# A change to a kernel

A Trainium2 kernel in raw Bass. Each change is traced through the code before it is run; then its result is given, and at the end why.

## The inputs

From the reference program:

~~~python
kernel_name = 'mk_flamingo_gated_d2_seqx_r8_606c4e'
~~~

The reference program's inputs, by name, type and shape:

~~~text
x: float32 [128, 64, 128]
ctx_1024: float32 [128, 64, 128]
mask_1x1xSxS2_ff0: float32 [1, 1, 64, 64]
mask_BxS2_bk1: bool [128, 64]
g_xattn: float32 [2]
g_ffn: float32 [2]
L0_xattn_Wq: float32 [128, 128]
L0_xattn_bq: float32 [128]
L0_xattn_Wk: float32 [128, 128]
L0_xattn_bk: float32 [128]
L0_xattn_Wv: float32 [128, 128]
L0_xattn_bv: float32 [128]
L0_xattn_Wo: float32 [128, 128]
L0_xattn_bo: float32 [128]
L0_ffn_router_w: float32 [8, 128]
L0_ffn_w_fc: float32 [8, 128, 512]
L0_ffn_b_fc: float32 [8, 512]
L0_ffn_w_proj: float32 [8, 512, 128]
L0_ffn_b_proj: float32 [8, 128]
L1_xattn_Wq: float32 [128, 128]
L1_xattn_bq: float32 [128]
L1_xattn_Wk: float32 [128, 128]
L1_xattn_bk: float32 [128]
L1_xattn_Wv: float32 [128, 128]
L1_xattn_bv: float32 [128]
L1_ffn_W1: float32 [512, 128]
L1_ffn_b1: float32 [512]
L1_ffn_W2: float32 [128, 512]
L1_ffn_b2: float32 [128]
~~~

## The kernel

This version passes the check below. Parts that the changes do not touch are left out, as marked.

~~~python
from contextlib import ExitStack
import concourse.bass as bass
from concourse import mybir
ALU = mybir.AluOpType
ACT = mybir.ActivationFunctionType
AX_X = mybir.AxisListType.X
F32 = mybir.dt.float32
F32R = mybir.dt.float32r
BF16 = mybir.dt.bfloat16
U8 = mybir.dt.uint8
U32 = mybir.dt.uint32
P = 128
BATCH, SEQ, DM = 128, 64, 128
NTOK = BATCH * SEQ
TILES = NTOK // P
QUAD = 4
SUPERS = TILES // QUAD
ST = QUAD * P
HEADS, DH = 16, 8
GROUPS = HEADS // 2
VW = 9
VB = 2 * GROUPS * VW
FMAX = 3.4028234663852886e38
LN_EPS = 1e-5
BANDS = 4
RT = ST
EXPERTS = 8
REGION = NTOK + RT
ETILES = (2 * NTOK + EXPERTS * (RT - 1)) // RT
RW = DM + 4
SPARE = ETILES - 2 * NTOK // RT
PADDED = EXPERTS + SPARE
MAGIC = 12582912.0
HID = 512
CHUNKS = HID // P
CT = 2 * QUAD
NCH = TILES // CT
# ... lines 38 to 44 stand in the diff
    mean, rstd = g["mean"], g["rstd"]
    tokens_to, weights_to, ball, tables, ends = (g[n] for n in ("tokens_to", "weights_to", "ball", "tables", "ends"))
    wq, wk, wv, wo, bv, bo = (sb(f"a_{n}", [P, DM], F32) for n in ("wq", "wk", "wv", "wo", "bv", "bo"))
    bq, bk = (sb(f"a_{n}", [P, 1], F32) for n in ("bq", "bk"))
    mask = sb("a_mask", [P, SEQ], F32)
    ctx_in = sb("a_ctx_in", [P, CTX_RING, QUAD, DM], F32)
    diff1, var1, nmr = (sb(f"a_{n}", [P, TILES], F32) for n in ("diff1", "var1", "nmr"))
    xn = sb("a_xn", [P, 2, QUAD, DM], F32)
    xn_t = sb("a_xn_t", [P, ST], F32)
    ctx_t = sb("a_ctx_t", [P, ST], F32)
    q_t = sb("a_q_t", [P, 2, ST], F32)
    spread = sb("a_spread", [P, 2, QUAD, ST], F32)
    own = sb("a_own", [P, QUAD], F32)
    own_bk = sb("a_own_bk", [P, QUAD], F32)
    vals = [sb(f"a_vals{u}", [P, QUAD, 2, VB], F32) for u in range(2)]
    probs = sb("a_probs", [P, 4, HEADS, SEQ], F32)
    top = sb("a_top", [P, 4, HEADS], F32)
    probs_t = sb("a_probs_t", [P, 2, GROUPS, P], F32)
    rsum = sb("a_rsum", [P, HEADS], F32)
    heads = sb("a_heads", [P, HEADS, DH], F32)
    heads_t = sb("a_heads_t", [P, P], F32)
    bias_hi, bias_mid, bias_row, ones_row = (sb(f"a_{n}", [65, P], BF16) for n in ("bias_hi", "bias_mid", "bias_row", "ones_row"))
    bias_rest = sb("a_bias_rest", [65, P], F32)
    TE = [P, CT, EXPERTS]
    rw = sb("r_rw", [EXPERTS, DM], F32)
    rw_t = sb("r_rw_t", [P, EXPERTS], F32)
    bias_rows = sb("r_bias_rows", [EXPERTS * (CHUNKS + 1), P], F32)
    raw = sb("r_raw", [P, 2, 2, HID], F32)
    parts = sb("r_parts", [P, 2, 4, HID], F32R)
    power = sb("r_power", [P, 2, QUAD], F32)
    mv = sb("r_mv", [P, TILES, 2], F32)
    rstd2, nmr2 = (sb(f"r_{n}", [P, TILES], F32) for n in ("rstd2", "nmr2"))
    rows = sb("r_rows", [P, RING, CT, 2, RW], F32)
    x2_t = sb("r_x2_t", [P, QUAD, P], F32)
    logits, work, order, earlier = (sb(f"r_{n}", TE, F32) for n in ("logits", "work", "order", "earlier"))
    hot = sb("r_hot", [P, 2, CT, EXPERTS], F32)
    chosen = sb("r_chosen", TE, BF16)
    best = sb("r_best", [P, 2, CT], F32)
    pick, diff, ratio, inv = (sb(f"r_{n}", [P, CT], F32) for n in ("pick", "diff", "ratio", "inv"))
    place = sb("r_place", [P, 2, TILES], U32)
    before, ones = (sb(f"r_{n}", [P, P], BF16) for n in ("before", "ones"))
    total, upto, resets = (sb(f"r_{n}", [P, EXPERTS, CT + 1], F32) for n in ("total", "upto", "resets"))
    base, count, ntile, tile_end, skip = (sb(f"r_{n}", [P, EXPERTS], F32)
                                          for n in ("base", "count", "ntile", "tile_end", "skip"))
    tnum, trow, texp, past = (sb(f"r_{n}", [P, ETILES], F32) for n in ("tnum", "trow", "texp", "past"))
    pad = sb("r_pad", [P, EXPERTS, RT // P, RW], F32)
    spare = sb("r_spare", [P, SPARE, RT // P, RW - DM], F32)
    wk1, wv1, bv1 = (sb(f"n_{n}", [P, DM], F32) for n in ("wk1", "wv1", "bv1"))
    bk1 = sb("n_bk1", [P, 1], F32)
    keys1 = sb("n_keys1", [P, 2, ST], F32)
    values1 = sb("n_values1", [P, 2, QUAD, DM], F32)
    ps_s = ctx.enter_context(nc.psum_tensor("a_ps_s", [P, BANDS, 2, QUAD, SEQ], F32))
    ps_pt = [ctx.enter_context(nc.psum_tensor(f"a_ps_pt{j}", [P, 4, P], F32)) for j in range(2)]
    ps_1 = ctx.enter_context(nc.psum_tensor("a_ps_1", [P, QUAD, P], F32))
    ps_o = ctx.enter_context(nc.psum_tensor("a_ps_o", [P, 512], F32))
    x_in = [sem(f"x_in{n}") for n in range(len(ROUNDS))]
    raw_in = [sem(f"r_raw_in{u}") for u in range(2)]
    sent = [sem(f"r_sent{r}") for r in range(RING)]
    loaded = [sem(f"a_loaded{b}") for b in range(CTX_RING)]
    keys_out, values_out = ([sem(f"n_{n}_out{u}") for u in range(2)] for n in ("keys", "values"))
    (gates_in, q_in, k_in, v_in, mask_in, wo_in, ident_step, gates_ready, bq_set, own_set, stats1, step1, var_ready,
     rstd_ready, nmr_ready, vals_set, ones_set, mask_set, bo_set, xn_ready, xt_ps, ct_ps, xt_sb, ct_sb, q_ps,
     k_ps, q_sb, k_sb, v_ps, v_sb, s_ps, s_sb, top_ready, shifted, pt_ps, pt_sb, o_ps, rsum_ready, o_sb, ot_ps, ot_sb,
     y_sb, stats2, bias_step) = (sem("a_" + n) for n in (
         "gates_in", "q_in", "k_in", "v_in", "mask_in", "wo_in", "ident_step", "gates_ready", "bq_set", "own_set", "stats1", "step1",
         "var_ready", "rstd_ready", "nmr_ready", "vals_set", "ones_set", "mask_set", "bo_set", "xn_ready",
         "xt_ps", "ct_ps", "xt_sb", "ct_sb", "q_ps", "k_ps", "q_sb", "k_sb", "v_ps", "v_sb", "s_ps", "s_sb",
         "top_ready", "shifted", "pt_ps", "pt_sb", "o_ps", "rsum_ready", "o_sb", "ot_ps", "ot_sb", "y_sb", "stats2", "bias_step"))
    (rw_in, bias_in, consts, const_step, resets_set, mv_ready, var2_ready, rstd2_ready, nmr2_ready, row_ready, x2t_ps, x2t_sb, l_ps,
     l_sb, small_ps, small_sb, hi_done, lo_done, weights_out, first_pick, second_pick, ratio_ready, cn_ps, placed, gate_set,
     ids, ends_ready, table_step, tables_ready, padded) = (sem("r_" + n) for n in (
         "rw_in", "bias_in", "consts", "const_step", "resets_set", "mv_ready", "var2_ready", "rstd2_ready", "nmr2_ready", "row_ready",
         "x2t_ps", "x2t_sb", "l_ps", "l_sb", "small_ps", "small_sb", "hi_done", "lo_done", "weights_out", "first_pick",
         "second_pick", "ratio_ready", "cn_ps", "placed", "gate_set", "ids", "ends_ready", "table_step", "tables_ready",
         "padded"))
    (kv_in, k1_ps, k1_sb, v1_ps, v1_raw, v1_sb) = (sem("n_" + n) for n in (
        "kv_in", "k1_ps", "k1_sb", "v1_ps", "v1_raw", "v1_sb"))
    FIRST_OPS, SECOND_OPS, PLACE_OPS, GATE_OPS = 5, 8, 7, 4
    CONSTS = 10
    ctx_view = d["ctx_1024"].rearrange("(a b) s c -> (b s) a c", b=2)
    x_view = d["x"].rearrange("(a b) s c -> (b s) a c", b=2)
    STEPS = range(0, SUPERS + 6)
    SCATTER_LAG = 18
    ENDS_AT, TABLES_AT = 75, 76
    turn = ps_o[:, TURN_AT:TURN_AT + P]
    def flat(bank):
# ... lines 131 to 136 stand in the diff
        first = EXPERTS * REGION + n * RT
        for columns, src in ((slice(0, DM), pad[:, 0, :, 0:DM]), (slice(DM, RW), spare[:, n])):
            eng.dma_start(tokens_to[bass.ds(first, RT), columns].rearrange("(p r) w -> p r w", p=P), src)\
                .then_inc(padded, 16)
    def padding_of(eng, e):
        end = eng.value_load(ends[0:1, e:e + 1], min_val=e * REGION, max_val=e * REGION + NTOK)
        eng.dma_start(tokens_to[bass.ds(end, RT), :].rearrange("(p r) w -> p r w", p=P), pad[:, e]).then_inc(padded, 16)
    block = ctx.enter_context(nc.Block())
    @block.sync
    def _(sp):
        def load_x(n):
            first, end = ROUNDS[n]
            sp.dma_start(x_sb[:, first:end, :], x_view[:, first:end, :]).then_inc(x_in[n], 16)
        def load_ctx(n):
            if n > SUPERS:
                return
            if n >= CTX_RING:
                sp.wait_ge(ct_ps, n - CTX_RING + 1)
            at = QUAD * (n % SUPERS)
            sp.dma_start(ctx_in[:, n % CTX_RING], ctx_view[:, at:at + QUAD, :]).then_inc(loaded[n % CTX_RING], 16)
        def store_keys(v):
            at = ST * ((v + 1) % SUPERS)
            sp.wait_ge(k1_sb, v + 1)
            sp.dma_start(g["keys_t"][:, at:at + ST], keys1[:, v % 2]).then_inc(keys_out[v % 2], 16)
        def store_values(v):
            at = QUAD * ((v + 1) % SUPERS)
            sp.wait_ge(v1_sb, v + 1)
            sp.dma_start(g["values"][:, at:at + QUAD, :], values1[:, v % 2]).then_inc(values_out[v % 2], 16)
        load_x(0)
        load_ctx(0)
        load_x(1)
        for dst, src in ((wv[:], d["L0_xattn_Wv"]), (bv[:], d["L0_xattn_bv"].partition_broadcast(P))):
            sp.dma_start(dst, src).then_inc(v_in, 16)
        load_ctx(1)
        for n, name in enumerate(("g_xattn", "g_ffn")):
            sp.dma_start(tg[:, 2 * n:2 * n + 2], d[name].partition_broadcast(P)).then_inc(gates_in, 16)
        for dst, name in ((wv1, "Wv"), (wk1, "Wk")):
            sp.dma_start(dst[:], d["L1_xattn_" + name]).then_inc(kv_in, 16)
        sp.dma_start(bv1[:], d["L1_xattn_bv"].partition_broadcast(P)).then_inc(kv_in, 16)
        sp.dma_start(bk1[:], d["L1_xattn_bk"].rearrange("(p a) -> p a", a=1)).then_inc(kv_in, 16)
        load_x(2)
        for dst, src in ((wo[:], d["L0_xattn_Wo"]), (bo[:], d["L0_xattn_bo"].partition_broadcast(P))):
            sp.dma_start(dst, src).then_inc(wo_in, 16)
        for n in range(2, CTX_RING):
            load_ctx(n)
        sp.dma_start(rw[:], d["L0_ffn_router_w"]).then_inc(rw_in, 16)
        sp.dma_start(bias_rows[0:EXPERTS * CHUNKS, :], d["L0_ffn_b_fc"].rearrange("e (a p) -> (e a) p", p=P))\
            .then_inc(bias_in, 16)
        sp.dma_start(bias_rows[EXPERTS * CHUNKS:, :], d["L0_ffn_b_proj"]).then_inc(bias_in, 16)
        for n in range(3, len(ROUNDS)):
            load_x(n)
        for s in range(0, SUPERS):
            load_ctx(s + CTX_RING)
            e = (s - 3) // 2
            if s % 2 and there(e, EXPERTS):
                sp.wait_ge(lo_done, e + 1)
                if e:
                    sp.wait_ge(weights_out, 16 * e)
                sp.dma_start(weights_to[:, e], parts[:, e % 2].bitcast(F32)).then_inc(weights_out, 16)
            e = s // 2
            if s % 2 == 0:
                if e >= 2:
                    sp.wait_ge(lo_done, e - 1)
                sp.dma_start(raw[:, e % 2, 0], d["L0_ffn_w_fc"][e]).then_inc(raw_in[e % 2], 16)
                sp.dma_start(raw[:, e % 2, 1].rearrange("p (a c) -> p a c", c=DM),
                             d["L0_ffn_w_proj"][e].rearrange("(a p) c -> p a c", p=P)).then_inc(raw_in[e % 2], 16)
            if s == 4:
                sp.wait_ge(consts, CONSTS)
                for n in range(SPARE):
                    spare_padding(sp, n)
            if s:
                store_keys(s - 1)
                store_values(s - 1)
        e = EXPERTS - 1
        sp.wait_ge(lo_done, e + 1)
        sp.wait_ge(weights_out, 16 * e)
        sp.dma_start(weights_to[:, e], parts[:, e % 2].bitcast(F32)).then_inc(weights_out, 16)
        store_keys(SUPERS - 1)
        store_values(SUPERS - 1)
        sp.wait_ge(ends_ready, 1)
# ... lines 217 to 224 left out
    def _(pool):
# ... lines 226 to 234 left out
                column = vals[u][SEQ * r:SEQ * r + SEQ].rearrange("p t b (g w) -> p (t b g) w", w=2 * VW)
                pool.memset(column[:, :, VW * r + DH], 1.0).then_inc(ones_set, 1)
        pool.wait_ge(ones_set, 4)
        pool.memset(power[:, 0], LN_EPS).then_inc(consts, 1)
        pool.memset(power[:, 1], -0.5).then_inc(consts, 1)
        pool.wait_ge(consts, 2)
        def scale(n):
            four = slice(QUAD * n, QUAD * n + QUAD)
            pool.tensor_tensor(rstd[:, four], var1[:, four], power[:, 1], ALU.pow).then_inc(rstd_ready, 1)
        pool.wait_ge(var_ready, 1)
        scale(0)
        pool.wait_ge(mask_in, 32)
        pool.tensor_scalar(mask[:], mask[:], FMAX, None, ALU.mult).then_inc(mask_set, 1)
        pool.wait_ge(var_ready, 2)
        scale(1)
        pool.wait_ge(gates_ready, 1)
        pool.wait_ge(wo_in, 32)
        pool.tensor_scalar(bo[:], bo[:], tg[:, 0:1], None, ALU.mult).then_inc(bo_set, 1)
        pool.tensor_scalar(wo[:], wo[:], tg[:, 0:1], None, ALU.mult).then_inc(bo_set, 1)
        pool.wait_ge(bo_set, 2)
        def bias_parts():
            pool.memset(ones_row[:], 1.0).then_inc(bias_step, 1)
            pool.memset(bias_row[:], 0.0).then_inc(bias_step, 1)
            pool.tensor_copy(bias_hi[:], bo[0:65]).then_inc(bias_step, 1)
            pool.wait_ge(bias_step, 3)
            pool.tensor_tensor(bias_rest[:], bo[0:65], bias_hi[:], ALU.subtract).then_inc(bias_step, 1)
            pool.wait_ge(bias_step, 4)
            pool.tensor_copy(bias_mid[:], bias_rest[:]).then_inc(bias_step, 1)
            pool.wait_ge(bias_step, 5)
            pool.tensor_tensor(bias_rest[:], bias_rest[:], bias_mid[:], ALU.subtract).then_inc(bias_step, 1)
            pool.wait_ge(bias_step, 6)
            pool.tensor_copy(bias_row[0:1], bias_hi[0:1]).then_inc(bias_step, 1)
            pool.wait_ge(bias_step, 7)
            pool.tensor_copy(bias_row[32:33], bias_mid[32:33]).then_inc(bias_step, 1)
            pool.wait_ge(bias_step, 8)
            pool.tensor_copy(bias_row[64:65], bias_rest[64:65]).then_inc(bias_step, 1)
            pool.wait_ge(bias_step, 9)
        def routing_consts(nth):
            if nth == 0:
                pool.memset(before[:], 1.0).then_inc(const_step, 1)
                pool.memset(ones[:], 1.0).then_inc(consts, 1)
                pool.memset(spare[:], 0.0).then_inc(const_step, 1)
            if nth == 1:
                pool.memset(pad[:], 0.0).then_inc(const_step, 1)
                pool.wait_ge(const_step, 3)
                pool.affine_select(out=before[:], in_=before[:], compare_op=ALU.is_gt, fill=0.0, base=0,
                                   pattern=[[1, P]], channel_multiplier=-1).then_inc(consts, 1)
                pool.iota(spare[:, :, :, 0], pattern=[[RT, SPARE], [1, RT // P]], base=2 * NTOK,
                          channel_multiplier=RT // P, allow_small_or_imprecise_dtypes=True).then_inc(consts, 1)
                pool.iota(pad[:, :, :, DM], pattern=[[RT, EXPERTS], [1, RT // P]], base=2 * NTOK + SPARE * RT,
                          channel_multiplier=RT // P, allow_small_or_imprecise_dtypes=True).then_inc(consts, 1)
            if nth == 2:
                pool.iota(order[:], pattern=[[0, CT], [-1, EXPERTS]], base=EXPERTS, channel_multiplier=0,
                          allow_small_or_imprecise_dtypes=True).then_inc(consts, 1)
                pool.iota(tnum[:], pattern=[[1, ETILES]], base=0, channel_multiplier=0,
                          allow_small_or_imprecise_dtypes=True).then_inc(consts, 1)
                pool.iota(base[:], pattern=[[REGION, EXPERTS]], base=0, channel_multiplier=0,
                          allow_small_or_imprecise_dtypes=True).then_inc(consts, 1)
                pool.iota(total[:, :, 0], pattern=[[REGION, EXPERTS]], base=0, channel_multiplier=0,
                          allow_small_or_imprecise_dtypes=True).then_inc(consts, 1)
            if nth == 3:
                every = rows[:].rearrange("p r t k w -> p (r t) k w")
                for k in range(2):
                    pool.iota(every[:, :, k, DM], pattern=[[2 * P, RING * CT]], base=k, channel_multiplier=2,
                              allow_small_or_imprecise_dtypes=True).then_inc(ids, 1)
                    pool.memset(every[:, :, k, DM + 2:RW], 0.0).then_inc(ids, 1)
        for s in STEPS:
            for j in range(QUAD):
                t = s * QUAD + j
                m = s - 2
                if there(t, TILES):
                    pool.wait_ge(top_ready, t + 1)
                    pool.tensor_tensor(probs[:, j], probs[:, j], top[:, j].unsqueeze(2).broadcast_to([P, HEADS, SEQ]),
                                       ALU.subtract).then_inc(shifted, 1)
                if t == TILES + 3 or j == 0 and there(m, SUPERS - 1):
                    m = min(t // QUAD - 2, SUPERS - 1) if j == 0 else SUPERS - 1
                    four = slice(QUAD * m, QUAD * m + QUAD)
                    pool.wait_ge(mv_ready, QUAD * m + QUAD)
                    pool.tensor_tensor(rstd2[:, four], mv[:, four, 1], power[:, 0], ALU.add).then_inc(var2_ready, 1)
                    pool.wait_ge(var2_ready, m + 1)
# ... lines 315 to 327 stand in the diff
                if j == 0 and s % 2 == 0 and RING <= c < NCH:
                    pool.wait_ge(sent[c % RING], rows_sent(c - RING))
                    pool.tensor_scalar(rows[:, c % RING, :, :, DM], rows[:, c % RING, :, :, DM],
                                       2.0 * P * CT * RING, 1.0, ALU.add, ALU.mult).then_inc(ids, 1)
                q = t - SCATTER_LAG
                if there(q, TILES):
                    c = q // CT
                    if q % CT == 0:
                        pool.wait_ge(row_ready, CT * c + CT)
                        pool.wait_ge(placed, PLACE_OPS * c + PLACE_OPS)
                        pool.wait_ge(gate_set, GATE_OPS * c + GATE_OPS)
                        pool.wait_ge(ids, 4 + max(0, c - RING + 1))
                    for k in range(2):
                        pool.indirect_dma_start(
                            tokens_to, bass.IndirectOffsetOnAxis(ap=place[:, k, q:q + 1], axis=0),
                            rows[:, c % RING, q % CT, k, :], None).then_inc(sent[c % RING], 16)
        for c in range(NCH - RING, NCH):
            pool.wait_ge(sent[c % RING], rows_sent(c))
    @block.scalar
    def _(act):
        def spread_keys(n, heads_of):
            for k in heads_of:
                act.activation(spread[:, n % 2, k], flat(ps_1), ACT.Identity,
                               bias=own_bk[:, k:k + 1], scale=own[:, k:k + 1]).then_inc(k_sb, 1)
        def normalise(n, ks):
            act.wait_ge(nmr_ready, n + 1)
            if n >= 2:
                act.wait_ge(xt_ps, n - 1)
            for k in ks:
                t = QUAD * n + k
                act.activation(xn[:, n % 2, k], x_sb[:, t], ACT.Identity, bias=nmr[:, t:t + 1], scale=rstd[:, t:t + 1])\
                    .then_inc(xn_ready, 1)
        def copy_context(n):
            act.wait_ge(ct_ps, n + 1)
            act.activation(ctx_t[:], flat(ps_1), ACT.Copy).then_inc(ct_sb, 1)
        def copy_x(n):
            act.wait_ge(xt_ps, n + 1)
            act.activation(xn_t[:], flat(ps_pt[0]), ACT.Copy).then_inc(xt_sb, 1)
        def queries(n):
            if n >= 2:
                act.wait_ge(s_ps, n * 2 - 2)
            act.wait_ge(q_ps, n + 1)
            act.activation(q_t[:, n % 2], flat(ps_pt[0]), ACT.Identity, bias=bq[:, 0:1], scale=DH ** -0.5)\
                .then_inc(q_sb, 1)
        for dst, src in ((wk[:], d["L0_xattn_Wk"]), (bk[:], d["L0_xattn_bk"].rearrange("(p a) -> p a", a=1))):
            act.dma_start(dst, src).then_inc(k_in, 16)
        for dst, src in ((wq[:], d["L0_xattn_Wq"]), (bq[:], d["L0_xattn_bq"].rearrange("(p a) -> p a", a=1))):
            act.dma_start(dst, src).then_inc(q_in, 16)
        for b in range(2):
            act.dma_start(mask[SEQ * b:SEQ * b + SEQ, :], d["mask_1x1xSxS2_ff0"].rearrange("a b q k -> (a b q) k"))\
                .then_inc(mask_in, 16)
        copy_context(0)
        normalise(0, range(QUAD))
        act.wait_ge(q_in, 32)
        act.activation(bq[:], bq[:], ACT.Copy, scale=DH ** -0.5).then_inc(bq_set, 1)
        act.wait_ge(own_set, 2)
        act.wait_ge(k_ps, 1)
        spread_keys(0, (0, 1))
        copy_x(0)
        spread_keys(0, (2, 3))
        act.wait_ge(bq_set, 1)
        queries(0)
        normalise(1, range(QUAD))
        act.wait_ge(gates_in, 32)
        act.activation(tg[:], tg[:], ACT.Tanh).then_inc(gates_ready, 1)
        act.wait_ge(gates_ready, 1)
        def tanh_values(v):
            act.wait_ge(v1_raw, v + 1)
            act.activation(values1[:, v % 2], values1[:, v % 2], ACT.Tanh).then_inc(v1_sb, 1)
        def next_keys(v):
            act.wait_ge(k1_ps, v + 1)
            if v >= 2:
                act.wait_ge(keys_out[v % 2], 16 * (v // 2))
            act.activation(keys1[:, v % 2], flat(ps_1), ACT.Identity, bias=bk1[:, 0:1]).then_inc(k1_sb, 1)
        def exponentials(t, j):
            if t - 2 >= 2:
                act.wait_ge(o_ps, t - 3)
            for h in range(2):
                act.wait_ge(pt_ps, t * 2 - 3 + h)
                act.activation(probs_t[:, j % 2, 4 * h:4 * h + 4, :], ps_pt[h][:], ACT.Exp).then_inc(pt_sb, 1)
# ... lines 408 to 410 left out
        def token_rows(m, ks):
# ... lines 412 to 415 left out
            for k in ks:
                t2 = QUAD * m + k
                act.activation(rows[:, r, QUAD * (m % 2) + k, :, 0:DM],
                               x_sb[:, t2].unsqueeze(1).broadcast_to([P, 2, DM]), ACT.Identity,
                               bias=nmr2[:, t2:t2 + 1], scale=rstd2[:, t2:t2 + 1]).then_inc(row_ready, 1)
# ... lines 421 to 673 left out
    def _(dve):
        def row_stats(n, first, end):
            if first == ROUNDS[n][0]:
                dve.wait_ge(x_in[n], 16)
            for t in range(first, end):
                dve.bn_stats(stats[:, t], x_sb[:, t]).then_inc(stats1, 1)
        def variances(nth):
            tiles = slice(*ROUNDS[nth])
            mu, df, var = mean[:, tiles], diff1[:, tiles], var1[:, tiles]
            two = stats[:, tiles]
            dve.wait_ge(stats1, tiles.stop)
            dve.tensor_tensor(mu, two[:, :, 1], two[:, :, 4], ALU.add).then_inc(step1, 1)
            dve.tensor_tensor(df, two[:, :, 1], two[:, :, 4], ALU.subtract).then_inc(step1, 1)
            dve.tensor_tensor(var, two[:, :, 2], two[:, :, 5], ALU.add).then_inc(step1, 1)
            dve.wait_ge(step1, nth * 6 + 1)
            dve.tensor_scalar(mu, mu, 0.5, None, ALU.mult).then_inc(step1, 1)
            dve.wait_ge(step1, nth * 6 + 2)
            dve.tensor_tensor(df, df, df, ALU.mult).then_inc(step1, 1)
            dve.wait_ge(step1, nth * 6 + 3)
            dve.tensor_scalar(var, var, 1.0 / DM, LN_EPS, ALU.mult, ALU.add).then_inc(step1, 1)
            dve.wait_ge(step1, nth * 6 + 6)
            dve.scalar_tensor_tensor(out=var, in0=df, scalar=0.25, in1=var, op0=ALU.mult, op1=ALU.add)\
                .then_inc(var_ready, 1)
        def offsets(n):
            four = slice(QUAD * n, QUAD * n + QUAD)
            dve.wait_ge(rstd_ready, n + 1)
            dve.scalar_tensor_tensor(out=nmr[:, four], in0=mean[:, four], scalar=-1.0, in1=rstd[:, four],
                                     op0=ALU.mult, op1=ALU.mult).then_inc(nmr_ready, 1)
# ... lines 702 to 775 left out
        row_stats(0, *ROUNDS[0])
        variances(0)
# ... lines 778 to 780 left out
        offsets(0)
# ... lines 782 to 785 left out
        row_stats(1, *ROUNDS[1])
        variances(1)
        offsets(1)
# ... lines 789 to 829 left out
                .then_inc(lo_done, 1)
        def place_tables():
            at = 0
            def then(ins):
                nonlocal at
                at += 1
                ins.then_inc(table_step, 1)
                dve.wait_ge(table_step, at)
            then(dve.tensor_tensor(count[:], total[:, :, 0], base[:], ALU.subtract))
            then(dve.tensor_scalar(ntile[:], count[:], 1.0 / RT, (RT - 1.0) / RT - 0.5 + 0.5 / RT, ALU.mult, ALU.add))
            then(dve.tensor_scalar(ntile[:], ntile[:], MAGIC, MAGIC, ALU.add, ALU.subtract))
            then(dve.memset(skip[:], 1.0))
            then(dve.tensor_tensor_scan(tile_end[:], skip[:], ntile[:], 0.0, ALU.mult, ALU.add))
            then(dve.tensor_scalar(skip[:], ntile[:], -float(RT), float(REGION), ALU.mult, ALU.add))
            then(dve.tensor_scalar(trow[:], tnum[:], float(RT), None, ALU.mult))
            then(dve.memset(texp[:], 0.0))
            for e in range(EXPERTS):
                then(dve.tensor_scalar(past[:], tnum[:], tile_end[:, e:e + 1], None, ALU.is_ge))
                then(dve.scalar_tensor_tensor(out=trow[:], in0=past[:], scalar=skip[:, e:e + 1], in1=trow[:],
                                              op0=ALU.mult, op1=ALU.add))
                then(dve.tensor_tensor(texp[:], texp[:], past[:], ALU.add))
            then(dve.tensor_scalar(texp[:], texp[:], EXPERTS - 1.0, None, ALU.min))
            dve.tensor_copy(tables[0:1, 0], trow[0:1, :]).then_inc(tables_ready, 1)
            dve.tensor_copy(tables[0:1, 1], texp[0:1, :]).then_inc(tables_ready, 1)
        def spreads(m):
            dve.wait_ge(stats2, QUAD * m + QUAD)
            for k in range(QUAD):
                dve.bn_aggr(mv[:, QUAD * m + k], stats[:, QUAD * m + k]).then_inc(mv_ready, 1)
        for s in STEPS:
            for j in range(QUAD):
                t = s * QUAD + j
                if j == 2 and there(s, SUPERS):
                    next_values(s)
                m = s - 2
                if there(t, TILES):
                    dve.wait_ge(s_ps, s * 2 + j // 2 + 1)
                    if t >= 4:
                        dve.wait_ge(pt_ps, t * 2 - 6)
                    dve.tensor_tensor(probs[:, j].rearrange("p (i k) q -> p i k q", i=BANDS), ps_s[:, :, j % 2],
                                      mask[:].unsqueeze(1).unsqueeze(1).broadcast_to([P, BANDS, QUAD, SEQ]),
                                      ALU.subtract).then_inc(s_sb, 1)
                if there(t - 3, TILES):
                    dve.wait_ge(o_ps, t - 2)
                    if t - 3 >= 1:
                        dve.wait_ge(ot_ps, t - 3)
                    o = ps_o[:, 0:VB].rearrange("p (h w) -> p h w", w=VW)
                    dve.reciprocal(rsum[:], o[:, :, DH]).then_inc(rsum_ready, 1)
                if j == 0 and there(s - 3, SUPERS):
                    take_logits(s - 3)
                c = (s - 4) // 2
                if j == 2 and s % 2 == 0 and there(c, NCH):
                    take_counts(c)
                if there(t - 3, TILES):
                    dve.wait_ge(rsum_ready, t - 2)
                    dve.tensor_tensor(heads[:], o[:, :, 0:DH], rsum[:].unsqueeze(2).broadcast_to([P, HEADS, DH]),
                                      ALU.mult).then_inc(o_sb, 1)
                if there(t - 4, TILES):
                    dve.wait_ge(o_ps, t - 2)
                    xs = x_sb[:, t - 4]
                    dve.tensor_tensor(xs, xs, turn, ALU.add).then_inc(y_sb, 1)
                if there(t - 5, TILES - 1):
                    dve.wait_ge(y_sb, t - 4)
                    dve.bn_stats(stats[:, t - 5], x_sb[:, t - 5]).then_inc(stats2, 1)
                if t - 4 == TILES - 1:
                    dve.wait_ge(y_sb, TILES)
                    dve.bn_stats(stats[:, t - 4], x_sb[:, t - 4]).then_inc(stats2, 1)
                if j == 0 and there(m, SUPERS - 1):
                    spreads(m)
                if t - 4 == TILES - 1:
                    spreads(SUPERS - 1)
                    row_offsets(SUPERS - 1)
                if s % 2 == 0 and there(c, NCH):
                    if j == 0:
                        first_choice(c)
                    if j == 1:
                        second_choice(c)
                    if j == 2:
                        places(c)
                        gates(c)
                if j == 1 and there(m, SUPERS - 1):
# ... lines 910 to 915 stand in the diff
                if j == 3 and there(s + 1, SUPERS):
# ... lines 917 to 934 stand in the diff
                if t == TABLES_AT:
                    place_tables()
def sweep(eng, step, peeled=2):
    for s in range(-2, peeled):
        step(s, s % 2)
    with eng.Fori(0, (SUPERS - peeled - 2) // 2) as i:
        step(i * 2 + peeled, 0)
        step(i * 2 + peeled + 1, 1)
    for s in range(SUPERS - 2, SUPERS + 2):
        step(s, s % 2)
def there(n, count):
    return not isinstance(n, int) or 0 <= n < count
def later(n, least):
    return not isinstance(n, int) or n >= least
def row(x, tile):
    return x[:, bass.ds(tile, 1), :].rearrange("p a c -> p (a c)")
BATCHES = ((0, 1), (1, 2), (2, 3), (3, 7), (7, 11), (11, 16))
SUMS_ON_DVE = 5
TWO_LOADS = ((0, 1), (1, 2), (2, 3), (3, 5), (5, 7), (7, 10), (10, 13), (13, 16))
def layer1_attention(nc, ctx, d, g, sb, sem):
    x_sb, ident, tg = g["x_sb"], g["ident"], g["tanh_gates"]
    rstd, wscale, ext = g["rstd"], g["wscale"], g["ext"]
    two = sb("c_two", [P, SUPERS, QUAD, 2, DM], F32)
    w = sb("c_w", [P, 2, CHUNKS, P], F32)
    wqt = sb("c_wqt", [P, 2, CHUNKS, P], BF16)
    wpeak = sb("c_wpeak", [P, 2], F32)
    wboth = sb("c_wboth", [2, 1], F32)
    winv = sb("c_winv", [P, 2], F32)
    magic = sb("c_magic", [P, 2], F32)
    eps = sb("c_eps", [P, 1], F32)
    warm = sb("c_warm", [P, 1], F32)
    wq, bq = sb("c_wq", [P, DM], F32), sb("c_bq", [P, 1], F32)
    keys_t, vals = sb("c_keys_t", [P, 2, ST], F32), sb("c_vals", [P, 2, QUAD, DM], F32)
    term_k, term_q = sb("c_term_k", [65, 2, QUAD, 2, SEQ], BF16), sb("c_term_q", [65, P], BF16)
    rows_in = sb("c_rows_in", [P, TILES, 6], F32)
    mv = sb("c_mv", [P, TILES, 2], F32)
    std = sb("c_std", [P, TILES], F32)
    xn = sb("c_xn", [P, 2, QUAD, DM], F32)
    xn_t = sb("c_xn_t", [P, ST], F32)
    q = sb("c_q", [P, ST], F32)
    ntop = sb("c_ntop", [P, 2, QUAD], F32)
    probs = sb("c_probs", [P, 2, QUAD, P], F32)
    rsum = sb("c_rsum", [P, 2, QUAD], F32)
    gain = sb("c_gain", [P, 2, QUAD], F32)
    probs_t = sb("c_probs_t", [P, QUAD, P], F32)
    def bank(name):
        return ctx.enter_context(nc.psum_tensor(name, [P, QUAD, P], F32))
    ps_x, ps_q, ps_pt, ps_w = (bank(f"c_ps_{n}") for n in ("x", "q", "pt", "w"))
    ps_s, ps_o = ([bank(f"c_ps_{n}{u}") for u in range(2)] for n in "so")
    two_in = [sem(f"c_two_in{n}") for n in range(len(TWO_LOADS))]
    k_in, m_in, v_in = ([sem(f"c_{n}_in{u}") for u in range(2)] for n in "kmv")
    names = ("w_in", "q_in", "mask_cast", "consts", "terms", "wpeak_ready", "wrows_ps", "wboth_ready", "wpeaks_ps",
             "wscaled", "winv_ready", "w_rounded", "w_clamped", "wt_ps", "wt_sb", "wt_out",
             "dve_summed", "dve_added", "pool_summed", "pool_added", "rows_ready", "mv_ready", "std_ready", "rstd_ready",
             "x_less", "xn_ready", "xt_ps", "xt_sb", "q_ps", "q_sb", "s_ps", "top_ready", "p_ready",
             "pt_ps", "pt_sb", "o_ps", "gain_ready", "x_out", "stats_out", "warmed")
    (w_in, q_in, mask_cast, consts, terms, wpeak_ready, wrows_ps, wboth_ready, wpeaks_ps,
     wscaled, winv_ready, w_rounded, w_clamped, wt_ps, wt_sb, wt_out,
     dve_summed, dve_added, pool_summed, pool_added, rows_ready, mv_ready, std_ready, rstd_ready,
     x_less, xn_ready, xt_ps, xt_sb, q_ps, q_sb, s_ps, top_ready, p_ready,
     pt_ps, pt_sb, o_ps, gain_ready, x_out, stats_out, warmed) = (sem("c_" + n) for n in names)
    two_view = g["results"][0:2 * NTOK, :].rearrange("(t p k) c -> p t k c", p=P, k=2)
    mask_rows = nc.dram_tensor("c_mask_rows", (SUPERS, ST), BF16, kind="Internal").ap()
    weights_out = g["ffn_weights"] = nc.dram_tensor("c_weights_out", (P, 2, CHUNKS, P), BF16, kind="Internal").ap()
    load_of = {s: n for n, (first, end) in enumerate(TWO_LOADS) for s in range(first, end)}
    batch_of = {s: n for n, (first, end) in enumerate(BATCHES) for s in range(first, end)}
    def tiles(s):
        return slice(s * QUAD, s * QUAD + QUAD)
    block = ctx.enter_context(nc.Block())
    @block.sync
    def _(sp):
        def load_two(n):
            first, end = TWO_LOADS[n]
            sp.dma_start(two[:, first:end].rearrange("p s t k c -> p (s t) k c"), two_view[:, QUAD * first:QUAD * end])\
                .then_inc(two_in[n], 16)
        def load_keys(n):
            sp.dma_start(keys_t[:, n % 2], g["keys_t"][:, n * ST:n * ST + ST]).then_inc(k_in[n % 2], 16)
        def load_mask(n):
            sp.dma_start(term_k[0:1, n % 2].rearrange("p t b k -> p (t b k)"), mask_rows[n:n + 1, :])\
                .then_inc(m_in[n % 2], 16)
# ... lines 1015 to 1083 left out
    def _(act):
# ... lines 1085 to 1109 left out
        for n in range(2):
            act.activation(w[:, n], w[:, n], ACT.Identity, scale=winv[:, n:n + 1], bias=magic[:, 0:1]).then_inc(w_rounded, 1)
        evict_x(1)
        for s in range(SUPERS + 1):
            u = s % 2
            if s >= 1:
# ... lines 1116 to 1118 left out
                act.activation(probs_t[:], ps_pt[:], ACT.Identity, scale=tg[:, 1:2]).then_inc(pt_sb, 1)
# ... lines 1120 to 1206 left out
    def _(dve):
# ... lines 1208 to 1226 left out
        def step(s, batch=None):
# ... lines 1228 to 1239 left out
            if p >= 0:
# ... lines 1241 to 1249 left out
                for e, op in enumerate((ALU.max, ALU.min)):
# ... lines 1251 to 1288 left out
def layer1_ffn(nc, ctx, d, g, sb, sem):
# ... lines 1290 to 1394 left out
    def _(act):
# ... lines 1396 to 1399 left out
        def round_x(n):
            room = xq32[:, n % ROOMS]
            act.wait_ge(n_ready, n + 1)
            act.activation(room, room, ACT.Identity, scale=qs[0][:, 1:2], bias=qs[0][:, 7:8]).then_inc(xt_ready, 1)
# ... lines 1404 to 1413 left out
        for s in range(SUPERS):
            if s + 2 < SUPERS:
                round_x(s + 2)
            for c in range(CHUNKS):
                act.wait_ge(h_ps, s * 4 + c + 1)
                act.activation(hid[:, s, c, :], ps_h[c][:].rearrange("p a b -> p (a b)"), ACT.Gelu,
                               bias=b1[:, c:c + 1], scale=outscale[:, 0:1]).then_inc(h_sb, 1)
# ... lines 1421 to 1423 left out
        for s in range(SUPERS):
            h = hid[:, s].rearrange("p c t -> p (c t)")
            act.activation(h, h, ACT.Identity, scale=qs[1][:, 1:2], bias=qs[1][:, 7:8]).then_inc(t_ready, 1)
# ... lines 1427 to 1463 left out
    def _(dve):
# ... lines 1465 to 1487 left out
        for s in range(SUPERS):
            for first, end in ((0, 2), (2, 4)) if s in (0, SUPERS - 1) else ((0, 4),):
                dve.wait_ge(h_sb, s * 4 + end)
                h = hid[:, s, first:end].rearrange("p c t -> p (c t)")
                for e, op in enumerate((ALU.max, ALU.min)):
# ... lines 1493 to 1525 left out
def experts(nc, ctx, d, g, sb, sem):
# ... lines 1527 to 1530 left out
    ROWS, SETS = 6, 3
# ... lines 1532 to 1549 left out
    with nc.Block() as block:
        @block.sync
        def _(sp):
            for n in range(ETILES):
# ... lines 1554 to 1558 left out
                first = sp.value_load(tables[0:1, 0, n:n + 1], min_val=0, max_val=EXPERTS * REGION + (SPARE - 1) * RT)
                sp.dma_start(rows_in[:, k], tokens_to[bass.ds(first, RT), :].rearrange("(p r) w -> p r w", p=P))\
# ... lines 1561 to 1586 left out
        def _(act):
            for t in range(-2, ETILES + 1):
# ... lines 1589 to 1611 left out
                if there(last, ETILES):
# ... lines 1613 to 1615 left out
                    for r in range(NR):
                        act.activation(y[:, last % 2, r], ps_r[:, r], ACT.Copy,
                                       scale=rows_in[:, last % ROWS, r, DM + 1:DM + 2]).then_inc(y_sb, 1)
# ... lines 1619 to 1690 left out
def scale_buffers(sb, sem, name):
    room = {n: sb(f"ln_{n}_{name}", [P, TILES], F32) for n in ("diff", "var")}
    room.update({n: sem(f"ln_{n}_{name}") for n in ("stats_out", "step", "var_ready", "std_ready", "done")})
    return room
def scales_on_dve(dve, g, room, nth, tiles):
# ... lines 1696 to 1710 left out
    dve.scalar_tensor_tensor(out=var, in0=diff, scalar=0.25, in1=var,
                             op0=ALU.mult, op1=ALU.add).then_inc(room["var_ready"], 1)
    dve.wait_ge(room["std_ready"], nth + 1)
    dve.reciprocal(rstd, var).then_inc(room["done"], 1)
def scales_on_act(act, room, nth, tiles=None):
    tiles = tiles or (slice(0, FIRST), slice(FIRST, TILES))[nth]
    act.wait_ge(room["var_ready"], nth + 1)
    act.activation(room["var"][:, tiles], room["var"][:, tiles], ACT.Sqrt).then_inc(room["std_ready"], 1)
STAGES = ((layer0,), (experts,), (layer1_attention,), (layer1_ffn,))
def flamingo(nc, d, stages=None):
    with ExitStack() as whole:
        g = {
# ... lines 1723 to 1731 left out
            "tables": whole.enter_context(nc.sbuf_tensor("tables", [1, 2, ETILES], U32)),
            "ends": whole.enter_context(nc.sbuf_tensor("ends", [1, EXPERTS], U32)),
# ... lines 1734 to 1771 left out
~~~

## The check

Each version is built for the chip and then run in the instruction-level simulator with its race detector on. The run must end, and the outputs must be finite and agree with the reference within bounds. A version can fail by a data race, a semaphore race, a deadlock, NaN or inf, wrong values, a read of memory that it has not written, or a refusal by the build. The simulator fills memory that was never written with NaN and refuses most reads of bytes that still belong to an earlier tile.

## Change 1, to the kernel above

~~~diff
--- before.py
+++ after.py
@@ -38,7 +38,7 @@
 RING = 4
 CTX_RING = 4
 FIRST = 3 * QUAD
-ROUNDS = [(0, 4), (4, 8), (8, 20), (20, 32), (32, 44), (44, 56), (56, 64)]
+ROUNDS = [(0, 4), (4, 8), (8, 16), (16, 32), (32, 48), (48, 64)]
 TURN_AT, LOGITS_AT, COUNTS_AT = 144, 272, 336
 def layer0(nc, ctx, d, g, sb, sem):
     x_sb, stats, ident, tg = g["x_sb"], g["stats"], g["ident"], g["tanh_gates"]
@@ -131,6 +131,8 @@
         return bank[:].rearrange("p a b -> p (a b)")
     def exps_of(t):
         return 2 * min(t + 1, TILES)
+    def round_of(n):
+        return next(r for r, (first, end) in enumerate(ROUNDS) if first <= QUAD * n < end)
     def rows_sent(c):
         return 16 * 2 * CT * (c // RING + 1)
     def spare_padding(eng, n):
@@ -315,13 +317,10 @@
                     pool.tensor_tensor(rstd2[:, four], rstd2[:, four], power[:, 1], ALU.pow).then_inc(rstd2_ready, 1)
                 if t == 1:
                     bias_parts()
-                r = 2 + s
-                if j == 2 and there(r, len(ROUNDS)):
-                    pool.wait_ge(var_ready, r + 1)
-                    scale(ROUNDS[r][0] // QUAD)
-                if j == 3 and there(r, len(ROUNDS)):
-                    for n in range(ROUNDS[r][0] // QUAD + 1, ROUNDS[r][1] // QUAD):
-                        scale(n)
+                n = t + 1
+                if 2 <= n < SUPERS:
+                    pool.wait_ge(var_ready, round_of(n) + 1)
+                    scale(n)
                 if s == 1:
                     routing_consts(j)
                 c = s // 2 - 1
@@ -910,6 +909,13 @@
                     row_offsets(m)
                 if j == 1 and s % 2 and there((s - 1) // 2, EXPERTS):
                     low_parts((s - 1) // 2)
+                if 2 <= t < SUPERS:
+                    offsets(t)
+                if t + 2 < SUPERS:
+                    r = round_of(t + 2)
+                    row_stats(r, QUAD * t + 2 * QUAD, QUAD * t + 3 * QUAD)
+                    if QUAD * t + 3 * QUAD == ROUNDS[r][1]:
+                        variances(r)
                 if there(t, TILES):
                     dve.wait_ge(s_sb, t + 1)
                     dve.tensor_reduce(top[:, j], probs[:, j], AX_X, ALU.max).then_inc(top_ready, 1)
@@ -917,18 +923,6 @@
                     values(s + 1)
                 if t == 0:
                     values(0)
-                r = 2 + s
-                if j < 3 and there(r, len(ROUNDS)):
-                    first, end = ROUNDS[r]
-                    if first + QUAD * j < end:
-                        row_stats(r, first + QUAD * j, first + QUAD * j + QUAD)
-                if j == 2 and there(r, len(ROUNDS)):
-                    variances(r)
-                if j == 3 and there(r, len(ROUNDS)):
-                    offsets(ROUNDS[r][0] // QUAD)
-                if j == 0 and there(r - 1, len(ROUNDS)) and r > 2:
-                    for n in range(ROUNDS[r - 1][0] // QUAD + 1, ROUNDS[r - 1][1] // QUAD):
-                        offsets(n)
                 if t == ENDS_AT:
                     dve.wait_ge(placed, PLACE_OPS * NCH)
                     dve.tensor_copy(ends[:], total[0:1, :, 0]).then_inc(ends_ready, 1)
~~~

### Trace

1. The hunks in order.
- Hunk 1: `ROUNDS` goes from seven entries to six: (0,4), (4,8), (8,16), (16,32), (32,48), (48,64). It touches `x_in`, `load_x`, `row_stats` and `variances`.
- Hunk 2: adds `round_of(n)`, the round that holds group n of four tiles.
- Hunk 3 (Pool): the per-step `scale` calls become one `scale(n)` per tile step t with `n = t + 1`, behind `var_ready >= round_of(n) + 1`. It touches `var1`, `rstd`, `rstd_ready`.
- Hunk 4 (Vector): adds per-t `offsets(t)`, one `row_stats` of group t+2, and `variances(r)` when a round closes. It touches `stats`, `mean`, `diff1`, `var1`, `nmr`, `stats1`, `step1`, `var_ready`, `nmr_ready`.
- Hunk 5 (Vector): removes the old placement of those three calls.

2. `ROUNDS`. Each entry starts and ends at a multiple of 4, and the six tile 0..63 without gaps. `x_in` is built from `len(ROUNDS)`, so it has six semaphores. `load_x(0)`, `(1)`, `(2)` are called by hand, then `range(3, len(ROUNDS))` gives 3, 4, 5. Every round is loaded once, and each semaphore reaches 16 once. Closed by the `load_x` loop.

3. `round_of`. Groups 0 and 1 give rounds 0 and 1. Groups 2, 3 give 2. Groups 4..7 give 3, groups 8..11 give 4, groups 12..15 give 5. For n in 0..15 `next` always finds an entry, so no StopIteration at build.

4. Does Vector compute statistics for every tile, and does `row_stats` wait for its load? At t = 0 the call is `row_stats(2, 8, 12)`, at t = 1 `row_stats(2, 12, 16)`, at t = 2 `row_stats(3, 16, 20)`, and at t = 13 `row_stats(5, 60, 64)`. `if first == ROUNDS[n][0]` waits on `x_in[n]` at t = 0, 2, 6, 10, the first quad of each round, and later quads follow on the same in-order queue. Tiles 8..63 are covered once. Closed.

5. When does each round close? `QUAD * t + 3 * QUAD == ROUNDS[r][1]` reads 4t + 12 = end.
- end 16: t = 1, `variances(2)`.
- end 32: t = 5, `variances(3)`.
- end 48: t = 9, `variances(4)`.
- end 64: t = 13, `variances(5)`.
The `step1` thresholds `nth * 6 + ...` stay consistent because rounds run in the order 0..5, each adding six. `dve.wait_ge(stats1, tiles.stop)` is met by 16, 32, 48, 64 increments. Each `variances` adds one to `var_ready`, so `var_ready` passes 2 to 3 at Vector t = 1, and 3 to 4 only at Vector t = 5.

6. First trips on Pool. At t = 1, n = 2: `pool.wait_ge(var_ready, 3)`. Could Pool's own previous work hold Vector back? Before it Pool waited for `top_ready >= 2`; Vector puts `variances(2)` before the `tensor_reduce` of t = 1 in its queue, so the third increment comes. `scale(2)` takes `rstd_ready` to 3. Vector at t = 2 runs `offsets(2)`, which waits `rstd_ready >= 3`. Met. At Pool t = 2, n = 3: `var_ready >= 3` already holds, `rstd_ready` becomes 4, and Vector's `offsets(3)` at t = 3 is met.

7. Middle trip, the first group of a four-group round. At Pool t = 3, n = 4, `round_of(4)` is 3, so Pool waits `var_ready >= 4`. Step 5 puts the fourth increment at Vector t = 5. Does Vector get to t = 5 without Pool? At Vector t = 4 the new line `if 2 <= t < SUPERS: offsets(t)` calls `offsets(4)`, whose first instruction is `dve.wait_ge(rstd_ready, n + 1)`, that is `rstd_ready >= 5`.

8. Who can raise `rstd_ready` from 4 to 5? The only printed increment is in `scale`, and the next call is the Pool `scale(4)` behind the `var_ready >= 4` wait. Who can raise `var_ready` from 3 to 4? Only `variances(3)`, in Vector's program at t = 5, after `offsets(4)` and after `row_stats(3, 28, 32)`. Vector's instruction stream cannot pass its own wait: the sequencer has one program counter, and the Trainium skill's architecture page says engines run in parallel and synchronise only through semaphores. So Vector at t = 4 waits for Pool at t = 3, and Pool at t = 3 waits for Vector at t = 5. A cycle.

9. Could timing break it? Neither count depends on speed: `var_ready` is at most 3 and `rstd_ready` at most 4 before the pair. If Vector stops even earlier, the hang is only sooner. Vector does not need `variances` of round 3 from anywhere else: the two calls outside the loop are `variances(0)` and `variances(1)`. The old code grouped a round's statistics, variance and first `scale` inside one step s, and hunk 5 removes that placement.

10. Remaining places. Pool's `scale` reads `var1` behind `var_ready` and `power[:, 1]` behind `consts >= 2`; the operands are unchanged. ACT's `normalise` waits `nmr_ready >= n + 1`, and `offsets` still runs in group order 2..15. The late `bn_stats(stats[:, t - 5], ...)` rewrites a tile long after its variance in the intended order. No new buffers, so no space growth.

11. Is an earlier fault possible? Before the cycle the new accesses are groups 2 and 3, whose reads are ordered by `var_ready`, `rstd_ready`, `stats1` and `step1`, as steps 5 and 6 show. Other uses of `ROUNDS` may stand in left-out lines; nothing printed makes them fail first. The same cycle would recur at groups 8 and 12.

12. Weighing. One fault, certain on every schedule: Vector at t = 4 in `offsets(4)` waits for `rstd_ready` 5, and Pool at t = 3 waits for `var_ready` 4, which Vector would only raise at t = 5. The forecast is a deadlock in layer 0, early in the main loop.

Verdict before the run: it deadlocks (chance of passing: 2 in 100).

### Result

The version deadlocked.

~~~text
DeadlockException: Deadlock detected!
simulate(): machine quiescent with 31 timeline(s) still parked — deadlock:
  core 0 I-1084: parked on SemWait { wait: SyncWait { sync_type: semaphore, id: 159, ant_name: Some("a_ot_ps"), wait_mode: sem_ge_imm, wait_value: Some(3), wait_reg: None }, receive_overhead_ns: 8 }
  core 0 I-2349: parked on SemWait { wait: SyncWait { sync_type: semaphore, id: 161, ant_name: Some("a_y_sb"), wait_mode: sem_ge_imm, wait_value: Some(2), wait_reg: None }, receive_overhead_ns: 12 }
  core 0 I-346: parked on SemWait { wait: SyncWait { sync_type: semaphore, id: 132, ant_name: Some("a_var_ready"), wait_mode: sem_ge_imm, wait_value: Some(4), wait_reg: None }, receive_overhead_ns: 35 }
[cut]
~~~

## Trying a fix

Trace step 7 found this fault: the a_var_ready wait of 4 in I-346 is Pool's at t = 3. The message is cut before a Vector wait on rstd_ready 5. The waits on a_ot_ps 3 and a_y_sb 2 likely stand in left-out lines, downstream. Groups 8 and 12 need the same cure.

~~~diff
--- before.py
+++ after.py
@@ -912,8 +912,9 @@
                 if 2 <= t < SUPERS:
                     offsets(t)
-                if t + 2 < SUPERS:
-                    r = round_of(t + 2)
-                    row_stats(r, QUAD * t + 2 * QUAD, QUAD * t + 3 * QUAD)
-                    if QUAD * t + 3 * QUAD == ROUNDS[r][1]:
+                if 2 * t + 2 < SUPERS:
+                    r = round_of(2 * t + 2)
+                    first = QUAD * (2 * t + 2)
+                    row_stats(r, first, first + 2 * QUAD)
+                    if first + 2 * QUAD == ROUNDS[r][1]:
                         variances(r)
                 if there(t, TILES):
~~~

Two groups of statistics per tile step close rounds 2 to 5 at Vector t = 0, 2, 4, 6, before the steps t = 2, 4, 8, 12 whose offsets need them through Pool's preceding step. Rounds, counts and buffers stay; every x load is still issued before the sync loop. No group's offsets come later than in the passing kernel. The remaining risk is a left-out line that depends on the old placement. Chance of passing: 88 in 100.

The patched version passed the check.

By the code rounds 2 to 5 now close at Vector t = 0, 2, 4 and 6, and the pass agrees with this: Pool's `scale` calls at t = 1, 3, 7 and 11 get their counts. The patch cures the cycle, groups 8 and 12 included, and leaves the waits as they were. It gives up one group of statistics per tile step: seven steps take two each. The patched version was not run on a chip.

## Why change 1 failed

The deciding rule is that a count must be raised without passing a wait that itself depends on the count. It comes from the code's own counts, and the Trainium skill's architecture page has engines synchronise only through semaphores, so a chip would hang too; not run. In the passing kernel, `variances(r)` at j = 2 preceded the round's first `offsets` at j = 3 in Vector's queue.

The trace in hindsight. Steps 7 and 8 decided it: the run shows the Pool half of the cycle, and the Vector half follows from the code. As written, rounds 2 to 5 close at Vector t = 1, 5, 9 and 13. The cycle that step 11 expects at groups 8 and 12 would have Pool at t = 7 and 11 wait for `variances` at Vector t = 9 and 13; the run stopped before either. Step 11 is wrong that only groups 2 and 3 are accessed anew before the cycle: Vector also runs `row_stats` on groups 4 and 5 at t = 2 and 3, behind `x_in[3]`, which adds no fault. Step 11 also left unseen uses of `ROUNDS` open. The patched version keeps the new `ROUNDS` and passes, so in the simulator they do no harm.

To carry over. When work done per round is spread over turns, write down for each group the turn of the producer of its count and the turns of both waits. A consumer's blocking wait placed on the producer's own queue before the producing call, as `offsets(4)` before `variances(3)`, closes a cycle when the count it waits for depends on that call.
